# A change to a kernel

A Trainium2 kernel in Tile for eight cores. Each change is traced through the code before it is run; then its result is given, and at the end why.

## The inputs

From the reference program:

~~~python
kernel_name = 'mk_adj_ffn_d1_adj_r2_a4f6fe'
~~~

The reference program's inputs, by name, type and shape, before any split over the cores:

~~~text
x: bfloat16 [32, 256, 128]
adj: bfloat16 [256, 256]
L0_gnn_W1: bfloat16 [256, 128]
L0_gnn_b1: bfloat16 [256]
L0_gnn_g1: bfloat16 [256]
L0_gnn_be1: bfloat16 [256]
L0_gnn_W2: bfloat16 [128, 256]
L0_gnn_b2: bfloat16 [128]
L0_gnn_g2: bfloat16 [128]
L0_gnn_be2: bfloat16 [128]
L0_ffn_Wg: bfloat16 [128, 8]
L0_ffn_bg: bfloat16 [8]
L0_ffn_W1: bfloat16 [8, 128, 256]
L0_ffn_b1: bfloat16 [8, 256]
L0_ffn_W2: bfloat16 [8, 256, 128]
L0_ffn_b2: bfloat16 [8, 128]
~~~

## The kernel

This version passes the check below.

~~~python
import concourse.bass as bass
import concourse.tile as tile
from concourse import library_config, mybir
from concourse.replica_groups import (
    PhysicalAddress,
    logical_to_physical_core_id,
    get_dma_mask_from_physical,
)
ACT = mybir.ActivationFunctionType
ALU = mybir.AluOpType
AX = mybir.AxisListType
F32 = mybir.dt.float32
BF16 = mybir.dt.bfloat16
PE = mybir.EngineType.PE
ACTE = mybir.EngineType.Activation
DVE = mybir.EngineType.DVE
POOL = mybir.EngineType.Pool
SP = mybir.EngineType.SP
EPS = 1e-5
E, D, H, P = 8, 128, 256, 128
def input_shard_spec():
    return {"x": (("core_a", "core_b", "hbm"), None, None)}
def kernel(tc: tile.TileContext, ins: dict, outs: list) -> None:
    nc = tc.nc
    out = outs[0]
    x = ins["x"]
    groups = [list(range(8))]
    GT = ((0, 1), (2, 3), (4, 5), (6, 7))
    SENDERS = (((1, 8),), ((1, 8),), ((1, 8),), ((1, 4), (4, 8)))
    with (
        tc.sbuf_pool(name="const", bufs=1) as cp,
        tc.sbuf_pool(name="work", bufs=1) as wp,
        tc.sbuf_pool(name="hbuf", bufs=5) as hp,
        tc.psum_pool(name="pacc", bufs=1) as pa,
    ):
        a_sb = cp.tile([P, 2, 256], BF16, name="a_sb")
        nc.scalar.dma_start(out=a_sb[:], in_=ins["adj"].rearrange("(p c) m -> p c m", c=2))
        x_sb = cp.tile([P, 8, D], BF16, name="x_sb")
        xh = [x_sb[:, 4 * h:4 * h + 4] for h in range(2)]
        for hf in range(2):
            nc.sync.dma_start(
                out=xh[hf].rearrange("p (b c) d -> p b c d", c=2),
                in_=x[2 * hf:2 * hf + 2].rearrange("b (p c) d -> p b c d", c=2),
            )
        gw1 = cp.tile([P, 2, D], BF16, name="gw1")
        nc.sync.dma_start(out=gw1[:], in_=ins["L0_gnn_W1"].rearrange("(k h) d -> h k d", k=2))
        gw2 = cp.tile([P, H], BF16, name="gw2")
        nc.sync.dma_start(out=gw2[:], in_=ins["L0_gnn_W2"][:, :])
        grow = cp.tile([6, P], BF16, name="grow")
        nc.sync.dma_start(out=grow[0:2], in_=ins["L0_gnn_g1"].rearrange("(k h) -> k h", k=2))
        nc.sync.dma_start(out=grow[2:4], in_=ins["L0_gnn_be1"].rearrange("(k h) -> k h", k=2))
        nc.sync.dma_start(out=grow[4:5], in_=ins["L0_gnn_g2"].rearrange("(o d) -> o d", o=1))
        nc.sync.dma_start(out=grow[5:6], in_=ins["L0_gnn_be2"].rearrange("(o d) -> o d", o=1))
        w1v = ins["L0_ffn_W1"].rearrange("e d h -> d e h")
        wg = cp.tile([P, E], BF16, name="wg")
        nc.sync.dma_start(out=wg[:], in_=ins["L0_ffn_Wg"][:, :])
        fw1 = cp.tile([P, E * H], BF16, name="fw1")
        nc.sync.dma_start(out=fw1[:].rearrange("d (e h) -> d e h", e=E), in_=w1v)
        fr0 = cp.tile([P, E * H], BF16, name="fr0")
        nc.sync.dma_start(out=fr0[:].rearrange("d (e h) -> d e h", e=E), in_=w1v[0:1].to_broadcast([P, E, H]))
        bgb = cp.tile([P, E], BF16, name="bgb")
        nc.sync.dma_start(out=bgb[:], in_=ins["L0_ffn_bg"].rearrange("(o e) -> o e", o=1).to_broadcast([P, E]))
        fw2 = cp.tile([P, E, 2, D], BF16, name="fw2")
        nc.sync.dma_start(out=fw2[:], in_=ins["L0_ffn_W2"].rearrange("e (k h) d -> h e k d", k=2))
        fb2 = cp.tile([P, D], BF16, name="fb2")
        nc.gpsimd.memset(fb2[:], 0.0)
        for r in range(2):
            nc.sync.dma_start(out=fb2[r:P:32], in_=ins["L0_ffn_b2"][4 * r:4 * r + 4])
        o_sb = [wp.tile([P, len(g) * D], BF16, name=f"o_sb{i}") for i, g in enumerate(GT)]
        gout = [wp.tile([P, 8, len(g) * D], BF16, name=f"gout{i}") for i, g in enumerate(GT)]
        with tc.manual_schedule(engines={PE, ACTE, DVE, POOL}):
            _body(tc, nc, ins, cp, wp, hp, pa, groups, GT, o_sb, a_sb, x_sb, xh, gw1, gw2, grow, wg, bgb, fw1, fr0, fw2, fb2)
        ov = out.rearrange("(r b) (p c) d -> p r b (c d)", r=8, c=2)
        with tc.collective(replica_groups=groups, shared_outs=[g[:] for g in gout], sems=len(GT) + 1) as cc:
            for arm in tc.SwitchCoreId([POOL, SP]):
                rank = arm.logical % 8
                if rank == 0:
                    phys = [logical_to_physical_core_id(arm.logical + r, arm.node_id_4) for r in range(8)]
                    num = [bin(get_dma_mask_from_physical(p, arm.pa.phys)).count("1") for p in phys]
                    cc.wait_entry_barrier(synchronizes=[g[:] for g in gout])
                    for g in range(len(GT)):
                        nc.sync.dma_start(out=ov[:, 0, g], in_=o_sb[g][:])
                        for h, (lo, hi) in enumerate(SENDERS[g]):
                            cc.wait_inc(cc.sems[g + h], sum(num[lo:hi]), acquire=[gout[g][:, lo:hi]])
                            nc.sync.dma_start(out=ov[:, lo:hi, g], in_=gout[g][:, lo:hi])
                else:
                    tgt = logical_to_physical_core_id(arm.logical - rank, arm.node_id_4)
                    pa0 = PhysicalAddress.from_phys(tgt, node_id=arm.node_id_4)
                    mask = get_dma_mask_from_physical(arm.pa.phys, tgt)
                    for g in range(len(GT)):
                        cc.remote_dma(
                            gout[g][:, rank], o_sb[g][:], remote_sem=cc.sems[g + (g == 3 and rank >= 4)],
                            pid=pa0.pnc, routing_id=pa0.rid, dma_engine_mask=mask,
                        )
def _body(tc, nc, ins, cp, wp, hp, pa, groups, GT, o_sb, a_sb, x_sb, xh, gw1, gw2, grow, wg, bgb, fw1, fr0, fw2, fb2):
    ones = cp.tile([P, P], F32, name="ones")
    nc.vector.memset(ones[:], 1.0)
    ones_bf = cp.tile([P, P], BF16, name="ones_bf")
    nc.vector.memset(ones_bf[:], 1.0)
    eps_t = cp.tile([P, 1], F32, name="eps_t")
    nc.vector.memset(eps_t[:], EPS)
    junk1 = cp.tile([P, 1], F32, name="junk1")
    nc.scalar.activation(junk1[:], eps_t[:], ACT.Abs_reciprocal_sqrt)
    ident_f = cp.tile([P, P], F32, name="ident_f")
    nc.gpsimd.affine_select(out=ident_f[:], in_=ones[:], pattern=[[-1, P]], compare_op=ALU.is_equal, fill=0.0, base=0, channel_multiplier=1)
    ident = cp.tile([P, P], BF16, name="ident")
    nc.gpsimd.affine_select(out=ident[:], in_=ones_bf[:], pattern=[[-1, P]], compare_op=ALU.is_equal, fill=0.0, base=0, channel_multiplier=1)
    mhalf = cp.tile([P, 4], F32, name="mhalf")
    nc.vector.memset(mhalf[:], -0.5)
    st_c = wp.tile([P, 8], F32, name="st_c")
    sg = wp.tile([P, 8], F32, name="sg")
    u_c = wp.tile([P, 4], F32, name="u_c")
    rsum = wp.tile([P, 2, 4], F32, name="rsum")
    for z in (st_c, sg, u_c, rsum):
        nc.vector.memset(z[:], 0.0)
    def rowsel(K, name):
        t = cp.tile([8 * K, K], F32, name=name)
        nc.vector.tensor_reduce(out=t[:], in_=ident_f[0:8 * K, 0:8 * K].rearrange("p (r j) -> p j r", j=K), axis=AX.X, op=ALU.add)
        return t
    s8 = rowsel(8, "s8")
    sel1 = cp.tile([64, 4], F32, name="sel1")
    s4 = rowsel(4, "s4")
    sel2 = cp.tile([32, 2], F32, name="sel2")
    s2 = wp.tile([64, 2], F32, name="s2")
    nc.vector.tensor_reduce(out=s2[:, 0:1], in_=s8[:, 0:4], axis=AX.X, op=ALU.add)
    nc.vector.tensor_reduce(out=s2[:, 1:2], in_=s8[:, 4:6], axis=AX.X, op=ALU.add)
    nc.vector.tensor_scalar_mul(sel1[:, 1:4:2], s8[:, 6:8], 0.125)
    nc.vector.tensor_scalar_mul(s4[:, 0:2], s4[:, 0:2], 1.0 / 16)
    nc.vector.tensor_scalar_mul(sel1[:, 0:4:2], s2[:], 1.0 / 8192)
    nc.vector.scalar_tensor_tensor(out=sel2[:], in0=s4[:, 2:4], scalar=1.0 / 8192, in1=s4[:, 0:2], op0=ALU.mult, op1=ALU.add)
    xn2 = [wp.tile([P, len(g), D], BF16, name=f"xn2_{i}") for i, g in enumerate(GT)]
    for t in xn2:
        nc.gpsimd.memset(t[:, :, 0:1], 1.0)
    msk = [wp.tile([P, len(g), P], BF16, name=f"mask{i}") for i, g in enumerate(GT)]
    st1 = wp.tile([8, P], F32, name="st1")
    gat1 = wp.tile([64, P], F32, name="gat1")
    st2 = wp.tile([4, P], F32, name="st2")
    gat2 = wp.tile([32, P], F32, name="gat2")
    bank0 = pa.tile([P, 4, D], F32, name="bank0")
    bank1 = pa.tile([P, 2, D], F32, name="bank1")
    bankz = pa.tile([P, 2 * D + 8 * E], F32, name="bankz")
    zps = bankz[:, 2 * D:].rearrange("p (t e) -> p t e", t=8)
    where = {2: (bank0, 0), 3: (bank0, 1), 4: (bank0, 2), 5: (bank0, 3), 0: (bank1, 0), 1: (bank1, 1), 6: (bankz, 0), 7: (bankz, 1)}
    bank0f = bank0[:].rearrange("p t d -> p (t d)")
    bank1f = bank1[:].rearrange("p t d -> p (t d)")
    def toks(ts):
        b, i = where[ts[0]]
        f = b[:] if b is bankz else b[:].rearrange("p t d -> p (t d)")
        return f[:, i * D:(i + len(ts)) * D]
    def tok(t):
        return toks((t,))
    def warm(n, cols=512, dst=None):
        dst = bank0f if dst is None else dst
        for _ in range(n):
            nc.tensor.matmul(dst[:, 0:cols], lhsT=ones_bf[:], rhs=ones_bf[:].unsqueeze(1).to_broadcast([P, cols // P, P]), start=True, stop=True, skip_group_check=True)
    def resid(t, n, first):
        nc.tensor.matmul(toks(tuple(range(t, t + n))), lhsT=ident[:], rhs=x_sb[:, t:t + n], start=first, stop=False, skip_group_check=True)
    with tc.psum_pool(name="p1", bufs=1) as pp:
        def sm(shape, dt, name):
            return pp.tile(shape, dt, name=name, tag="s", bufs=1)
        def hb(shape, dt, name):
            return pp.tile(shape, dt, name=name, tag="h", bufs=4)
        mv = [wp.tile([P, 4, 2], F32, name=f"mv{h}") for h in range(2)]
        rstd = [wp.tile([P, 4], F32, name=f"rstd{h}") for h in range(2)]
        nm = [wp.tile([P, 4], F32, name=f"nm{h}") for h in range(2)]
        xs = [[wp.tile([P, D], BF16, name=f"xs{h}_{i}") for i in range(4)] for h in range(2)]
        lns = [wp.tile([P, 4, 6], F32, name=f"lns{h}") for h in range(2)]
        def bns(h, i):
            nc.vector.bn_stats(out=lns[h][:, i], in_=xh[h][:, i])
        def bna(h):
            for i in range(4):
                nc.vector.bn_aggr(out=mv[h][:, i], in_=lns[h][:, i])
        def ln1_rstd(h):
            nc.scalar.activation(rstd[h][:], mv[h][:, :, 1], ACT.Abs_reciprocal_sqrt, bias=eps_t[:, 0:1])
        def ln1_nm(h):
            nc.vector.scalar_tensor_tensor(out=nm[h][:], in0=mv[h][:, :, 0], scalar=-1.0, in1=rstd[h][:], op0=ALU.mult, op1=ALU.mult)
        def ln1_tile(h, i, eng):
            sc = rstd[h][:, i:i + 1]
            if eng == ACTE:
                nc.scalar.activation(xs[h][i][:], xh[h][:, i], ACT.Identity, bias=nm[h][:, i:i + 1], scale=sc)
            else:
                (nc.vector if eng == DVE else nc.gpsimd).tensor_scalar(out=xs[h][i][:], in0=xh[h][:, i], scalar1=mv[h][:, i, 0:1], scalar2=sc, op0=ALU.subtract, op1=ALU.mult)
        warm(7)
        a0 = wp.tile([P, 2, 256], BF16, name="a0")
        nc.gpsimd.affine_select(out=a0[:], in_=a_sb[:], pattern=[[1, 2], [-1, 256]], compare_op=ALU.not_equal, fill=0.0, base=0, channel_multiplier=2)
        cm = cp.tile([P, P], BF16, name="cm")
        nc.gpsimd.tensor_scalar(out=cm[:], in0=ident_f[:], scalar1=1.0 / P, scalar2=None, op0=ALU.subtract)
        gwt = wp.tile([P, 4, P], BF16, name="gwt")
        gwf = wp.tile([P, 4, P], F32, name="gwf")
        rs = wp.tile([P, 2], F32, name="rs")
        ajunk = wp.tile([P, 512], BF16, name="ajunk")
        ajunk2 = wp.tile([P, 256], BF16, name="ajunk2")
        for i in range(4):
            bns(0, i)
        nc.scalar.activation(ajunk[:, 0:256], a_sb[:, 0], ACT.Identity, accum_out=rs[:, 0:1])
        nc.scalar.activation(ajunk2[:], a_sb[:, 1], ACT.Identity, accum_out=rs[:, 1:2])
        bna(0)
        ln1_rstd(0)
        bns(1, 0)
        bns(1, 1)
        ps_cs = sm([P, 2], F32, "ps_cs")
        av = a0[:].rearrange("p c (q k) -> p c k q", k=2)
        for c in range(2):
            for c2 in range(2):
                nc.tensor.matmul(ps_cs[:, c:c + 1], lhsT=av[:, c2, c], rhs=ones_bf[:, 0:1], start=(c2 == 0), stop=(c2 == 1))
        deg = wp.tile([P, 2], F32, name="deg")
        nc.vector.tensor_add(deg[:], rs[:], ps_cs[:])
        dinv = wp.tile([P, 2], F32, name="dinv")
        nc.scalar.activation(dinv[:], deg[:], ACT.Abs_reciprocal_sqrt, bias=ones[:, 0:1])
        for m in msk:
            nc.gpsimd.memset(m[:], 0.0)
        ps_w = hb([P, 2, P], BF16, "ps_w")
        for k in range(2):
            nc.tensor.transpose(ps_w[:, k], gw1[:, k], ident[:])
        warm(2, 256)
        ln1_nm(0)
        ln1_tile(0, 0, DVE)
        dd = [wp.tile([P, P], BF16, name=f"dd{c}") for c in range(2)]
        for c in range(2):
            nc.vector.tensor_scalar(out=dd[c][:], in0=ident[:], scalar1=dinv[:, c:c + 1], scalar2=None, op0=ALU.mult)
        nc.scalar.copy(gwt[:, 0:2], ps_w[:])
        ln1_tile(0, 3, ACTE)
        for i in range(2, 4):
            bns(1, i)
        bna(1)
        ln1_tile(0, 1, DVE)
        ln1_tile(0, 2, DVE)
        nc.scalar.copy(gwf[:, 0], gwt[:, 0])
        aw = a_sb[:].rearrange("p c (q k) -> p c k q", k=2)
        ps_at = [hb([P, 2, P], F32, f"ps_at{c}") for c in range(2)]
        at = [wp.tile([P, 256], BF16, name=f"at{c}") for c in range(2)]
        for c in range(2):
            for c2 in range(2):
                nc.tensor.matmul(ps_at[c][:, c2], lhsT=aw[:, c2, c], rhs=dd[c2][:], start=True, stop=(c2 != c))
                if c2 == c:
                    nc.tensor.matmul(ps_at[c][:, c2], lhsT=ident[:], rhs=dd[c2][:], start=False, stop=True)
            nc.scalar.activation(at[c][:].rearrange("p (k q) -> p k q", k=2), ps_at[c][:], ACT.Identity, scale=dinv[:, c:c + 1])
            if c == 0:
                ln1_rstd(1)
        ln1_nm(1)
        ps_gw = sm([P, 14], F32, "ps_gw")
        nc.tensor.matmul(ps_gw[:, 0:6], lhsT=grow[:], rhs=ident[0:6, 0:6], start=True, stop=True)
        nc.tensor.matmul(ps_gw[:, 6:14], lhsT=cm[:], rhs=wg[:], start=True, stop=True)
        aggT = wp.tile([P, 4, 256], BF16, name="aggT")
        gb = wp.tile([P, 14], F32, name="gb")
        ps_agg = [hb([P, 256], F32, f"ps_agg{b}") for b in range(4)]
        ps_h = [[None, None], [None, None]]
        s12 = wp.tile([P, 2, 6], F32, name="s12")
        def agg(b):
            for c in range(2):
                nc.tensor.matmul(ps_agg[b][:], lhsT=xs[b // 2][2 * (b % 2) + c][:], rhs=at[c][:], start=(c == 0), stop=(c == 1))
        def agg_out(b):
            if b % 2 == 0:
                nc.scalar.activation(aggT[:, b], ps_agg[b][:], ACT.Identity, accum_out=sg[:, b:b + 1])
            else:
                nc.vector.tensor_scalar(out=aggT[:, b], in0=ps_agg[b][:], scalar1=1.0, scalar2=0.0, op0=ALU.mult, op1=ALU.add, accum_out=sg[:, b:b + 1])
        def h1(q):
            for k in (1, 0):
                ps_h[k][q] = hb([P, 512], F32, f"ps_h{k}{q}")
                nc.tensor.matmul(ps_h[k][q][:], lhsT=gwt[:, k], rhs=aggT[:, 2 * q:2 * q + 2].rearrange("p b n -> p (b n)"), start=True, stop=True)
        def h1_stat(q):
            nc.scalar.activation(ajunk[:], ps_h[0][q][:], ACT.Square, accum_out=st_c[:, 4 + q:5 + q])
            nc.vector.bn_stats(out=s12[:, q], in_=ps_h[1][q][:])
        agg(0)
        ln1_tile(1, 3, ACTE)
        agg_out(0)
        agg(1)
        ln1_tile(1, 0, DVE)
        ln1_tile(1, 1, DVE)
        ln1_tile(1, 2, DVE)
        agg_out(1)
        nc.vector.tensor_copy(gb[:], ps_gw[:])
        agg(2)
        agg(3)
        agg_out(2)
        agg_out(3)
        h1(0)
        h1_stat(0)
        h1(1)
        h1_stat(1)
        nc.vector.bn_aggr(out=st_c[:, 6:8], in_=s12[:].rearrange("p a s -> p (a s)"))
        nc.vector.scalar_tensor_tensor(out=st_c[:, 7:8], in0=st_c[:, 6:7], scalar=st_c[:, 6:7], in1=st_c[:, 7:8], op0=ALU.mult, op1=ALU.add)
        ps_s1 = sm([8, P], F32, "ps_s1")
        nc.tensor.matmul(ps_s1[:], lhsT=sg[:], rhs=gwf[:, 0], start=True, stop=False)
        warm(4, 256)
        nc.tensor.matmul(ps_s1[:], lhsT=st_c[:], rhs=ident_f[:], start=False, stop=True)
        nc.vector.tensor_copy(st1[:], ps_s1[:])
        with tc.collective(replica_groups=groups, shared_outs=[gat1[:]], sems=1) as cc:
            inc = cc.remote_dma_broadcast_einops(gat1[:], st1[:], remote_sem=cc.sems[0], repeat="R p f -> S (R p) f")
            cc.wait_inc(cc.sems[0], inc, acquire=[gat1[:]])
        fw1p = wp.tile([P, E * H], BF16, name="fw1p")
        wgc = wp.tile([P, 2 * E], BF16, name="wgc")
        nc.vector.tensor_copy(wgc[:, 0:E], gb[:, 6:14])
        ng = wp.tile([P, 5], F32, name="ng")
        nc.vector.tensor_scalar_mul(ng[:], gb[:, 0:5], -1.0)
        nc.vector.tensor_copy(ng[:, 1:2], gb[:, 1:2])
        nc.vector.tensor_tensor(out=wgc[:, E:], in0=gb[:, 6:14], in1=wgc[:, 0:E], op=ALU.subtract)
        nc.vector.tensor_tensor(out=fw1p[:, 0:1024], in0=fw1[:, 0:1024], in1=fr0[:, 0:1024], op=ALU.subtract)
        ps_wx = [bank1f.bitcast(BF16), bank0f.bitcast(BF16)]
        for k in range(2):
            nc.tensor.transpose(ps_wx[0][:, k * P:(k + 1) * P], gw2[:, k * P:(k + 1) * P], ident[:])
        nc.scalar.copy(gwt[:, 2:4].rearrange("p k d -> p (k d)"), ps_wx[0][:, 0:2 * P])
        nc.gpsimd.tensor_copy(gwf[:, 2:4], gwt[:, 2:4])
        xTr = wp.tile([P, 8, P], BF16, name="xTr")
        for t in range(8):
            nc.tensor.transpose(ps_wx[1][:, t * P:(t + 1) * P], x_sb[:, t], ident[:])
        nc.scalar.copy(xTr[:].rearrange("p t d -> p (t d)"), ps_wx[1])
        resid(6, 2, True)
        def zadd(t, lhsT):
            for j in range(2):
                nc.tensor.matmul(zps[:, t], lhsT=lhsT, rhs=wgc[:, j * E:(j + 1) * E], start=False, stop=False, skip_group_check=True)
        warm(2, 256, bank1f[:, 0:2 * D])
        def bn_head(ps, n, gam, name):
            v = wp.tile([P, n], F32, name=name + "v")
            if n == 1:
                nc.vector.tensor_scalar(out=v[:], in0=ps[:, 0:1], scalar1=ps[:, 0:1], scalar2=ps[:, 1:2], op0=ALU.mult, op1=ALU.subtract)
            else:
                nc.scalar.activation(v[:], ps[:, 0:n], ACT.Square)
                nc.vector.tensor_sub(v[:], v[:], ps[:, n:2 * n])
            r = wp.tile([P, n], F32, name=name + "r")
            nc.scalar.activation(r[:], v[:], ACT.Abs_reciprocal_sqrt, bias=eps_t[:, 0:1], scale=-1.0)
            gm = wp.tile([P, n], F32, name=name + "g")
            nc.vector.tensor_tensor(out=gm[:], in0=ps[:, 0:n], in1=gam, op=ALU.mult)
            return r, gm
        ps_g1 = sm([P, 4], F32, "ps_g1")
        nc.tensor.matmul(ps_g1[:], lhsT=gat1[:], rhs=sel1[:], start=True, stop=True)
        r1, gm1 = bn_head(ps_g1, 2, ng[:, 0:2], "b1")
        sc1 = wp.tile([P, 2], F32, name="sc1")
        t0 = wp.tile([P, 1], F32, name="t0")
        nt1 = wp.tile([P, 1], F32, name="nt1")
        nc.vector.tensor_mul(sc1[:], r1[:], gb[:, 0:2])
        nc.vector.scalar_tensor_tensor(out=t0[:], in0=r1[:, 0:1], scalar=gm1[:, 0:1], in1=gb[:, 2:3], op0=ALU.mult, op1=ALU.add)
        nc.vector.scalar_tensor_tensor(out=nt1[:], in0=r1[:, 1:2], scalar=gm1[:, 1:2], in1=gb[:, 3:4], op0=ALU.mult, op1=ALU.subtract)
        rl = [[wp.tile([P, 512], BF16, name=f"rl{k}{q}") for q in range(2)] for k in range(2)]
        nc.scalar.activation(rl[0][0][:], ps_h[0][0][:], ACT.Relu, bias=t0[:], scale=sc1[:, 0:1])
        nc.vector.tensor_scalar(out=rl[1][0][:], in0=ps_h[1][0][:], scalar1=sc1[:, 1:2], scalar2=nt1[:], op0=ALU.mult, op1=ALU.max)
        nc.scalar.activation(rl[0][1][:], ps_h[0][1][:], ACT.Relu, bias=t0[:], scale=sc1[:, 0:1], accum_out=rsum[:, 0, 2:3])
        nc.vector.scalar_tensor_tensor(out=rl[1][1][:], in0=ps_h[1][1][:], scalar=sc1[:, 1:2], in1=nt1[:].to_broadcast([P, 512]), op0=ALU.mult, op1=ALU.max, accum_out=rsum[:, 1, 2:3])
        for t in range(8):
            zadd(t, xTr[:, t])
        warm(5, 256, bank1f[:, 0:2 * D])
        ps_o = [hb([P, 512], F32, f"ps_o{q}") for q in range(2)]
        for q in range(2):
            for k in range(2):
                nc.tensor.matmul(ps_o[q][:], lhsT=gwt[:, 2 + k], rhs=rl[k][q][:], start=(k == 0), stop=(k == 1))
        so = wp.tile([P, 6], F32, name="so")
        nc.vector.bn_stats(out=so[:], in_=ps_o[0][:])
        nc.scalar.activation(ajunk[:], ps_o[1][:], ACT.Square, accum_out=u_c[:, 3:4])
        nc.vector.bn_aggr(out=u_c[:, 0:2], in_=so[:])
        nc.vector.scalar_tensor_tensor(out=u_c[:, 1:2], in0=u_c[:, 0:1], scalar=u_c[:, 0:1], in1=u_c[:, 1:2], op0=ALU.mult, op1=ALU.add)
        ps_s2 = sm([4, P], F32, "ps_s2")
        for k in range(2):
            nc.tensor.matmul(ps_s2[:], lhsT=rsum[:, k], rhs=gwf[:, 2 + k], start=(k == 0), stop=False)
        warm(1, 256, bank1f[:, 0:2 * D])
        nc.tensor.matmul(ps_s2[:], lhsT=u_c[:], rhs=ident_f[:], start=False, stop=True)
        nc.vector.tensor_copy(st2[:], ps_s2[:])
        with tc.collective(replica_groups=groups, shared_outs=[gat2[:]], sems=1) as cc:
            inc = cc.remote_dma_broadcast_einops(gat2[:], st2[:], remote_sem=cc.sems[0], repeat="R p f -> S (R p) f")
            cc.wait_inc(cc.sems[0], inc, acquire=[gat2[:]])
        nc.gpsimd.load_library(library_config._reserved_10)
        nc.vector.tensor_tensor(out=fw1p[:, 1024:], in0=fw1[:, 1024:], in1=fr0[:, 1024:], op=ALU.subtract)
        nc.sync.dma_start(out=fw1p[0:1, :], in_=ins["L0_ffn_b1"].rearrange("(o e) h -> o (e h)", o=1))
        resid(0, 2, True)
        resid(2, 4, True)
        wm = hb([P, 512], F32, "wm")
        warm(2, 256, wm[:])
        ps_g2 = sm([P, 2], F32, "ps_g2")
        nc.tensor.matmul(ps_g2[:], lhsT=gat2[:], rhs=sel2[:], start=True, stop=True)
        warm(6, 512, wm[:])
        r2, gm2 = bn_head(ps_g2, 1, ng[:, 4:5], "b2")
        sc2 = wp.tile([P, 1], F32, name="sc2")
        t2 = wp.tile([P, 1], F32, name="t2")
        nc.vector.scalar_tensor_tensor(out=t2[:], in0=r2[:], scalar=gm2[:], in1=gb[:, 5:6], op0=ALU.mult, op1=ALU.add)
        nc.vector.tensor_mul(sc2[:], r2[:], gb[:, 4:5])
        yT = [wp.tile([P, 256], BF16, name=f"yT{i}") for i in range(4)]
        def ymake(i):
            src = ps_o[i // 2][:, (i % 2) * 256:(i % 2) * 256 + 256]
            if i != 2:
                nc.scalar.activation(yT[i][:], src, ACT.Identity, bias=t2[:], scale=sc2[:])
            else:
                nc.vector.tensor_scalar(out=yT[i][:], in0=src, scalar1=sc2[:], scalar2=t2[:], op0=ALU.mult, op1=ALU.add)
        def yadd(i):
            for c in range(2):
                nc.tensor.matmul(tok(2 * i + c), lhsT=yT[i][:, c * P:(c + 1) * P], rhs=ident[:], start=False, stop=False, skip_group_check=True)
            for c in range(2):
                zadd(2 * i + c, yT[i][:, c * P:(c + 1) * P])
        mv2 = [wp.tile([P, len(g), 2], F32, name=f"mv2_{i}") for i, g in enumerate(GT)]
        rs2 = [wp.tile([P, len(g)], F32, name=f"rs2_{i}") for i, g in enumerate(GT)]
        ln2 = [wp.tile([P, len(g), 6], F32, name=f"ln2_{i}") for i, g in enumerate(GT)]
        def st_bn(g, lo, hi):
            for i in range(lo, hi):
                nc.vector.bn_stats(out=ln2[g][:, i], in_=tok(GT[g][i]))
        def st_ag(g):
            for i in range(len(GT[g])):
                nc.vector.bn_aggr(out=mv2[g][:, i], in_=ln2[g][:, i])
        ymake(0)
        ymake(2)
        yadd(0)
        yadd(2)
        ymake(1)
        ymake(3)
        yadd(1)
        st_bn(0, 0, 2)
        for i in range(2):
            nc.vector.bn_aggr(out=mv2[0][:, i], in_=ln2[0][:, i])
            nc.scalar.activation(rs2[0][:, i:i + 1], mv2[0][:, i, 1:2], ACT.Abs_reciprocal_sqrt, bias=eps_t[:, 0:1])
        nc.scalar.activation(junk1[:], eps_t[:], ACT.Gelu)
        yadd(3)
        warm(3, 512, wm[:])
    with tc.psum_pool(name="p2", bufs=1, reuse_waits="tile") as pp:
        def sm(shape, dt, name):
            return pp.tile(shape, dt, name=name, tag="t", bufs=1)
        xT = [wp.tile([P, len(g) * P], BF16, name=f"xT{i}") for i, g in enumerate(GT)]
        maskT = [wp.tile([P, len(g) * P], BF16, name=f"maskT{i}") for i, g in enumerate(GT)]
        mbc = [wp.tile([P, E, len(g) * P], BF16, name=f"mbc{i}") for i, g in enumerate(GT)]
        def ve_add(g):
            ve[g] = wp.tile([P, len(GT[g])], F32, name=f"ve{g}")
            nc.vector.tensor_scalar_add(ve[g][:], mv2[g][:, :, 1], EPS)
        def rs_pool(g):
            nc.gpsimd.tensor_tensor(out=rs2[g][:], in0=ve[g][:], in1=mhalf[:, 0:len(GT[g])], op=ALU.pow)
        top, sco, ve = {}, {}, {}
        def gate_score(g, part):
            n, t = len(GT[g]), GT[g][0]
            if part == 0:
                sco[g] = wp.tile([P, n, E], F32, name=f"sco{g}")
                if g == 0:
                    for i in range(n):
                        nc.vector.scalar_tensor_tensor(out=sco[g][:, i], in0=zps[:, t + i], scalar=rs2[g][:, i:i + 1], in1=bgb[:], op0=ALU.mult, op1=ALU.add)
                else:
                    nc.vector.tensor_tensor(out=sco[g][:], in0=zps[:, t:t + n], in1=rs2[g][:].unsqueeze(2).to_broadcast([P, n, E]), op=ALU.mult)
            else:
                nc.vector.tensor_tensor(out=sco[g][:], in0=sco[g][:], in1=bgb[:].unsqueeze(1).to_broadcast([P, n, E]), op=ALU.add)
        def gate_max(g):
            n = len(GT[g])
            top[g] = wp.tile([P, n, 8], F32, name=f"top{g}")
            for i in range(n):
                nc.vector.max(out=top[g][:, i], in_=sco[g][:, i])
        def gate_top(g):
            n = len(GT[g])
            nc.vector.tensor_tensor(
                out=msk[g][:].rearrange("p n (q s) -> p n q s", s=32)[:, :, :, 0:2], in0=sco[g][:].rearrange("p n (r q) -> p n q r", r=2),
                in1=top[g][:, :, 1:2].unsqueeze(3).to_broadcast([P, n, 4, 2]), op=ALU.is_ge)
        def gate_T(g):
            n = len(GT[g])
            ps_m = sm([P, n, P], BF16, f"ps_m{g}")
            for i in range(n):
                nc.tensor.transpose(ps_m[:, i], msk[g][:, i], ident[:])
            return ps_m
        def mask_bc(g, e):
            n, p = len(GT[g]) * P, 32 * (e % 4) + e // 4
            if e < NPOOL[g]:
                nc.gpsimd.partition_broadcast(mbc[g][:, e], maskT[g][p:p + 1, :], channels=P)
            else:
                nc.sync.dma_start(out=mbc[g][:, e], in_=maskT[g][p:p + 1, :].unsqueeze(1).to_broadcast([1, P, n]))
        def bias2(g):
            for i in range(len(GT[g])):
                nc.tensor.matmul(tok(GT[g][i]), lhsT=maskT[g][:, i * P:(i + 1) * P], rhs=fb2[:], start=False, stop=False, skip_group_check=True)
        steps = []
        for g, ts in enumerate(GT):
            w = 1 if len(ts) == 4 else 2
            steps += [(g, tuple(range(e, e + w))) for e in range(0, E, w)]
        PRE = (11, 12, 15)
        hgs, hms, pss, xcp = {}, {}, {}, []
        def up(s):
            g, es = steps[s]
            ps1 = pss[s]
            n = 512 // len(es)
            pv = ps1[:].rearrange("p a f -> p (a f)").rearrange("p (j k n) -> p j k n", k=2, n=n)
            for j, e in enumerate(es):
                for k in range(2):
                    nc.tensor.matmul(pv[:, j, k], lhsT=fw1p[:, e * H + k * P:e * H + (k + 1) * P], rhs=hms[s][:, j] if s in PRE else xT[g][:], start=True, stop=True)
        def mul(s):
            g, es = steps[s]
            n = 512 // len(es)
            if s in PRE:
                hms[s] = hp.tile([P, len(es), n], BF16, name="xm", tag="xm", bufs=len(PRE))
                nc.vector.tensor_tensor(
                    out=hms[s][:], in0=xT[g][:].unsqueeze(1).to_broadcast([P, len(es), n]), in1=mbc[g][:, es[0]:es[-1] + 1], op=ALU.mult)
                return
            hm = hp.tile([P, 1024], BF16, name="hm", tag="hm", bufs=16)
            m = mbc[g][:, es[0]:es[-1] + 1]
            nc.vector.tensor_tensor(
                out=hm[:].rearrange("p (j k n) -> p j k n", k=2, n=n), in0=hgs[s][:].rearrange("p (j k n) -> p j k n", k=2, n=n),
                in1=m.unsqueeze(2).to_broadcast([P, len(es), 2, n]), op=ALU.mult)
            hms[s] = hm[:].rearrange("p (j k n) -> p j k n", k=2, n=n)
        def down(s):
            g, es = steps[s]
            for i in range(len(GT[g])):
                for j, e in enumerate(es):
                    for k in range(2):
                        nc.tensor.matmul(tok(GT[g][i]), lhsT=hms[s][:, j, k, i * P:(i + 1) * P], rhs=fw2[:, e, k], start=False, stop=(e == E - 1 and k == 1), skip_group_check=True)
        def ln2_norm(g, i):
            nc.vector.tensor_scalar(out=xn2[g][:, i, 1:], in0=tok(GT[g][i])[:, 1:], scalar1=mv2[g][:, i, 0:1], scalar2=rs2[g][:, i:i + 1], op0=ALU.subtract, op1=ALU.mult)
        def ln2_T(g):
            n = len(GT[g])
            ps_x = sm([P, n, P], BF16, f"ps_x{g}")
            for i in range(n):
                nc.tensor.transpose(ps_x[:, i], xn2[g][:, i], ident[:])
            return ps_x
        vcopy, acopy = nc.vector.tensor_copy, nc.scalar.copy
        XC = (vcopy, vcopy, acopy, vcopy)
        MC = (vcopy, vcopy, vcopy, acopy)
        NPOOL = (4, 3, 4, 3)
        pend = {}
        def up_alloc(s):
            if s not in pss:
                pss[s] = pp.tile([P, 2, 512], F32, name=f"ps1_{s}", tag="b", bufs=2)
        def gelu(s):
            hg = hp.tile([P, 1024], BF16, name="hg", tag="hg", bufs=16)
            nc.scalar.activation(hg[:], pss[s][:].rearrange("p a f -> p (a f)"), ACT.Gelu)
            hgs[s] = hg
            if s in PRE:
                n = 512 // len(steps[s][1])
                hms[s] = hg[:].rearrange("p (j k n) -> p j k n", k=2, n=n)
        def evac(i):
            nc.scalar.copy(o_sb[i][:], toks(GT[i]))
        order = (
            "b10 n00 n01 b11 T0 sa0 xc0 ag1 mx0 up0 ve1 b20 pow1 tp0 b30 mT0 b21 ge0 up1 b31 ag2 mc0 ve2 n11 mk05 "
            "ge1 pow2 up2 sa1 n10 mk04 sb1 ag3 mk01 bias0 sa2 ge2 T1 mx1 mk07 up3 sb2 mk02 tp1 xc1 mx2 mk06 n20 "
            "mk00 mT1 ge3 up4 mc1 mk03 ve3 tp2 mk13 mu0 bias1 pow3 ge4 mT2 up5 mk15 mu1 mk11 dn0 mk16 ge5 mc2 n30 "
            "mk10 up6 mk17 mu2 mk12 dn1 mk27 ge6 mu3 mk22 dn2 mk14 mk21 sa3 n21 dn3 mk25 mu4 mk20 T2 up7 ev0 mk26 "
            "sb3 mu5 xc2 dn4 mk24 ge7 mx3 up8 tp3 dn5 mu7 ge8 mT3 up9 mu6 mc3 dn7 mu8 ge9 mk30 mk34 dn6 n31 mk23 "
            "mk33 up10 mu11 ev1 mk32 mk37 mu9 T3 up11 mk31 ge10 mk36 xc3 dn8 mu12 mk35 ge11 bias2 mu10 up12 dn9 "
            "ge12 up13 dn10 ge13 mu15 up14 dn11 mu13 ge14 up15 dn12 ev2 mu14 ge15 bias3 dn13 dn14 dn15 ev3 "
        )
        up_alloc(0)
        for tok_ in order.split():
            k = tok_.rstrip("0123456789")
            a = tok_[len(k):]
            if k in ("up", "ge", "mu", "dn"):
                s = int(a)
                if k == "up":
                    up_alloc(s)
                    up(s)
                elif k == "ge":
                    gelu(s)
                elif k == "mu":
                    mul(s)
                else:
                    down(s)
                continue
            g = int(a[0]) if a else 0
            if k == "b":
                st_bn(g, int(a[1]), int(a[1]) + 1)
            elif k == "ag":
                st_ag(g)
            elif k == "ve":
                ve_add(g)
            elif k == "pow":
                rs_pool(g)
            elif k == "n":
                ln2_norm(g, int(a[1]))
            elif k == "T":
                pend[k, g] = ln2_T(g)
            elif k == "xc":
                XC[g](xT[g][:].rearrange("p (i f) -> p i f", i=len(GT[g])), pend["T", g][:])
            elif k in ("sa", "sb"):
                gate_score(g, 0 if k == "sa" else 1)
            elif k == "mx":
                gate_max(g)
            elif k == "tp":
                gate_top(g)
            elif k == "mT":
                pend[k, g] = gate_T(g)
            elif k == "mc":
                MC[g](maskT[g][:].rearrange("p (i f) -> p i f", i=len(GT[g])), pend["mT", g][:])
            elif k == "bias":
                bias2(g)
            elif k == "mk":
                mask_bc(g, int(a[1]))
            elif k == "ev":
                evac(g)
~~~

## The check

Each version is built for the chip and then run in the instruction-level simulator with its race detector on. The run must end, and the outputs must be finite and agree with the reference within bounds. A version can fail by a data race, a semaphore race, a deadlock, NaN or inf, wrong values, a read of memory that it has not written, or a refusal by the build. The simulator fills memory that was never written with NaN and refuses most reads of bytes that still belong to an earlier tile. Tile gives a tile its slot at its first write; tiles of one tag take their slots in the order in which the code first writes them, while other ready work may be reordered; a deadlock over slots is found when the kernel is built.

## Change 1, to the kernel above

~~~diff
--- before.py
+++ after.py
@@ -373,16 +373,16 @@
         nc.vector.scalar_tensor_tensor(out=t2[:], in0=r2[:], scalar=gm2[:], in1=gb[:, 5:6], op0=ALU.mult, op1=ALU.add)
         nc.vector.tensor_mul(sc2[:], r2[:], gb[:, 4:5])
         yT = [wp.tile([P, 256], BF16, name=f"yT{i}") for i in range(4)]
-        def ymake(i):
-            src = ps_o[i // 2][:, (i % 2) * 256:(i % 2) * 256 + 256]
-            if i != 2:
-                nc.scalar.activation(yT[i][:], src, ACT.Identity, bias=t2[:], scale=sc2[:])
+        def ymake(i, lo, hi, eng):
+            o, c = yT[i][:, lo:hi], (i % 2) * 256
+            if eng == ACTE:
+                nc.scalar.activation(o, ps_o[i // 2][:, c + lo:c + hi], ACT.Identity, bias=t2[:], scale=sc2[:])
             else:
-                nc.vector.tensor_scalar(out=yT[i][:], in0=src, scalar1=sc2[:], scalar2=t2[:], op0=ALU.mult, op1=ALU.add)
-        def yadd(i):
-            for c in range(2):
+                nc.vector.tensor_scalar(out=o, in0=ps_o[i // 2][:, c + lo:c + hi], scalar1=sc2[:], scalar2=t2[:], op0=ALU.mult, op1=ALU.add)
+        def yadd(i, cs=(0, 1)):
+            for c in cs:
                 nc.tensor.matmul(tok(2 * i + c), lhsT=yT[i][:, c * P:(c + 1) * P], rhs=ident[:], start=False, stop=False, skip_group_check=True)
-            for c in range(2):
+            for c in cs:
                 zadd(2 * i + c, yT[i][:, c * P:(c + 1) * P])
         mv2 = [wp.tile([P, len(g), 2], F32, name=f"mv2_{i}") for i, g in enumerate(GT)]
         rs2 = [wp.tile([P, len(g)], F32, name=f"rs2_{i}") for i, g in enumerate(GT)]
@@ -393,19 +393,28 @@
         def st_ag(g):
             for i in range(len(GT[g])):
                 nc.vector.bn_aggr(out=mv2[g][:, i], in_=ln2[g][:, i])
-        ymake(0)
-        ymake(2)
-        yadd(0)
-        yadd(2)
-        ymake(1)
-        ymake(3)
-        yadd(1)
-        st_bn(0, 0, 2)
-        for i in range(2):
+        def ln2_norm(g, i):
+            nc.vector.tensor_scalar(out=xn2[g][:, i, 1:], in0=tok(GT[g][i])[:, 1:], scalar1=mv2[g][:, i, 0:1], scalar2=rs2[g][:, i:i + 1], op0=ALU.subtract, op1=ALU.mult)
+        def stat0(i):
             nc.vector.bn_aggr(out=mv2[0][:, i], in_=ln2[0][:, i])
             nc.scalar.activation(rs2[0][:, i:i + 1], mv2[0][:, i, 1:2], ACT.Abs_reciprocal_sqrt, bias=eps_t[:, 0:1])
+        ymake(0, 0, P, ACTE)
+        ymake(2, 0, 2 * P, DVE)
+        yadd(0, (0,))
+        ymake(0, P, 2 * P, ACTE)
+        yadd(2)
+        ymake(3, 0, P, DVE)
+        yadd(0, (1,))
+        ymake(1, 0, 2 * P, ACTE)
+        yadd(3, (0,))
+        st_bn(0, 0, 1)
+        stat0(0)
+        yadd(1)
+        st_bn(0, 1, 2)
+        stat0(1)
         nc.scalar.activation(junk1[:], eps_t[:], ACT.Gelu)
-        yadd(3)
+        ln2_norm(0, 0)
+        ymake(3, P, 2 * P, DVE)
         warm(3, 512, wm[:])
     with tc.psum_pool(name="p2", bufs=1, reuse_waits="tile") as pp:
         def sm(shape, dt, name):
@@ -455,52 +464,47 @@
         def bias2(g):
             for i in range(len(GT[g])):
                 nc.tensor.matmul(tok(GT[g][i]), lhsT=maskT[g][:, i * P:(i + 1) * P], rhs=fb2[:], start=False, stop=False, skip_group_check=True)
-        steps = []
-        for g, ts in enumerate(GT):
-            w = 1 if len(ts) == 4 else 2
-            steps += [(g, tuple(range(e, e + w))) for e in range(0, E, w)]
-        PRE = (11, 12, 15)
+        steps = [(0, (i,), tuple(range(e, e + 4))) for i in range(2) for e in range(0, E, 4)]
+        steps += [(g, (0, 1), (e, e + 1)) for g in range(1, 4) for e in range(0, E, 2)]
+        PRE = (8, 13, 15)
         hgs, hms, pss, xcp = {}, {}, {}, []
         def up(s):
-            g, es = steps[s]
+            g, ts, es = steps[s]
             ps1 = pss[s]
             n = 512 // len(es)
             pv = ps1[:].rearrange("p a f -> p (a f)").rearrange("p (j k n) -> p j k n", k=2, n=n)
             for j, e in enumerate(es):
                 for k in range(2):
-                    nc.tensor.matmul(pv[:, j, k], lhsT=fw1p[:, e * H + k * P:e * H + (k + 1) * P], rhs=hms[s][:, j] if s in PRE else xT[g][:], start=True, stop=True)
+                    nc.tensor.matmul(pv[:, j, k], lhsT=fw1p[:, e * H + k * P:e * H + (k + 1) * P], rhs=hms[s][:, j] if s in PRE else xT[g][:, ts[0] * P:ts[0] * P + n], start=True, stop=True)
         def mul(s):
-            g, es = steps[s]
+            g, ts, es = steps[s]
             n = 512 // len(es)
             if s in PRE:
                 hms[s] = hp.tile([P, len(es), n], BF16, name="xm", tag="xm", bufs=len(PRE))
                 nc.vector.tensor_tensor(
-                    out=hms[s][:], in0=xT[g][:].unsqueeze(1).to_broadcast([P, len(es), n]), in1=mbc[g][:, es[0]:es[-1] + 1], op=ALU.mult)
+                    out=hms[s][:], in0=xT[g][:, ts[0] * P:ts[0] * P + n].unsqueeze(1).to_broadcast([P, len(es), n]), in1=mbc[g][:, es[0]:es[-1] + 1, ts[0] * P:ts[0] * P + n], op=ALU.mult)
                 return
             hm = hp.tile([P, 1024], BF16, name="hm", tag="hm", bufs=16)
-            m = mbc[g][:, es[0]:es[-1] + 1]
+            m = mbc[g][:, es[0]:es[-1] + 1, ts[0] * P:ts[0] * P + n]
             nc.vector.tensor_tensor(
                 out=hm[:].rearrange("p (j k n) -> p j k n", k=2, n=n), in0=hgs[s][:].rearrange("p (j k n) -> p j k n", k=2, n=n),
                 in1=m.unsqueeze(2).to_broadcast([P, len(es), 2, n]), op=ALU.mult)
             hms[s] = hm[:].rearrange("p (j k n) -> p j k n", k=2, n=n)
         def down(s):
-            g, es = steps[s]
-            for i in range(len(GT[g])):
+            g, ts, es = steps[s]
+            for i, t in enumerate(ts):
                 for j, e in enumerate(es):
                     for k in range(2):
-                        nc.tensor.matmul(tok(GT[g][i]), lhsT=hms[s][:, j, k, i * P:(i + 1) * P], rhs=fw2[:, e, k], start=False, stop=(e == E - 1 and k == 1), skip_group_check=True)
-        def ln2_norm(g, i):
-            nc.vector.tensor_scalar(out=xn2[g][:, i, 1:], in0=tok(GT[g][i])[:, 1:], scalar1=mv2[g][:, i, 0:1], scalar2=rs2[g][:, i:i + 1], op0=ALU.subtract, op1=ALU.mult)
-        def ln2_T(g):
-            n = len(GT[g])
-            ps_x = sm([P, n, P], BF16, f"ps_x{g}")
-            for i in range(n):
-                nc.tensor.transpose(ps_x[:, i], xn2[g][:, i], ident[:])
+                        nc.tensor.matmul(tok(GT[g][t]), lhsT=hms[s][:, j, k, i * P:(i + 1) * P], rhs=fw2[:, e, k], start=False, stop=(e == E - 1 and k == 1), skip_group_check=True)
+        def ln2_T(g, tiles=(0, 1)):
+            ps_x = sm([P, len(tiles), P], BF16, f"ps_x{g}_{tiles[0]}")
+            for i in tiles:
+                nc.tensor.transpose(ps_x[:, i - tiles[0]], xn2[g][:, i], ident[:])
             return ps_x
         vcopy, acopy = nc.vector.tensor_copy, nc.scalar.copy
-        XC = (vcopy, vcopy, acopy, vcopy)
-        MC = (vcopy, vcopy, vcopy, acopy)
-        NPOOL = (4, 3, 4, 3)
+        XC = (vcopy, vcopy, vcopy, acopy)
+        MC = (vcopy, vcopy, vcopy, vcopy)
+        NPOOL = (4, 3, 4, 4)
         pend = {}
         def up_alloc(s):
             if s not in pss:
@@ -510,18 +514,19 @@
             nc.scalar.activation(hg[:], pss[s][:].rearrange("p a f -> p (a f)"), ACT.Gelu)
             hgs[s] = hg
             if s in PRE:
-                n = 512 // len(steps[s][1])
+                n = 512 // len(steps[s][2])
                 hms[s] = hg[:].rearrange("p (j k n) -> p j k n", k=2, n=n)
         def evac(i):
             nc.scalar.copy(o_sb[i][:], toks(GT[i]))
         order = (
-            "b10 n00 n01 b11 T0 sa0 xc0 ag1 mx0 up0 ve1 b20 pow1 tp0 b30 mT0 b21 ge0 up1 b31 ag2 mc0 ve2 n11 mk05 "
-            "ge1 pow2 up2 sa1 n10 mk04 sb1 ag3 mk01 bias0 sa2 ge2 T1 mx1 mk07 up3 sb2 mk02 tp1 xc1 mx2 mk06 n20 "
-            "mk00 mT1 ge3 up4 mc1 mk03 ve3 tp2 mk13 mu0 bias1 pow3 ge4 mT2 up5 mk15 mu1 mk11 dn0 mk16 ge5 mc2 n30 "
-            "mk10 up6 mk17 mu2 mk12 dn1 mk27 ge6 mu3 mk22 dn2 mk14 mk21 sa3 n21 dn3 mk25 mu4 mk20 T2 up7 ev0 mk26 "
-            "sb3 mu5 xc2 dn4 mk24 ge7 mx3 up8 tp3 dn5 mu7 ge8 mT3 up9 mu6 mc3 dn7 mu8 ge9 mk30 mk34 dn6 n31 mk23 "
-            "mk33 up10 mu11 ev1 mk32 mk37 mu9 T3 up11 mk31 ge10 mk36 xc3 dn8 mu12 mk35 ge11 bias2 mu10 up12 dn9 "
-            "ge12 up13 dn10 ge13 mu15 up14 dn11 mu13 ge14 up15 dn12 ev2 mu14 ge15 bias3 dn13 dn14 dn15 ev3 "
+            "b10 Tt0 n01 xt0 b11 up0 ag1 b21 y3 Tt1 ve1 ge0 up1 b20 pow1 sa0 ag2 mx0 xt1 ge1 tp0 ve2 n11 "
+            "mT0 pow2 up2 n10 mc0 sa1 mk02 mk05 ge2 T1 sb1 sa2 up3 mx1 xc1 mk01 mk06 tp1 sb2 bias0 mx2 ge3 mT1 "
+            "mk00 up4 mk07 tp2 mc1 n20 mk03 mk04 mT2 n21 ge4 bias1 mk10 up5 mc2 mk15 mu0 mk21 T2 bias2 mk24 ge5 "
+            "b31 up6 mk20 b30 mk26 xc2 dn0 mk11 mu2 ge6 mk16 mk12 up7 ag3 mu8 mk13 dn2 ve3 mu1 ge7 pow3 mk27 up8 "
+            "mu3 mk17 dn1 ge8 sa3 sb3 mk14 dn3 mx3 n30 up10 mk25 tp3 ev0 mu4 up9 mu5 mT3 dn4 ge9 mc3 n31 dn5 mk36 "
+            "mk32 mu7 ge10 mk33 T3 mk37 up11 mu6 mk22 mk34 dn7 xc3 mk23 ge11 mk35 mu13 dn6 mk30 mu10 up12 ev1 "
+            "mk31 mu9 up13 ge12 mu11 dn8 dn10 ge13 mu12 up14 mu15 dn11 ge14 dn9 up15 mu14 ev2 dn13 ge15 dn12 dn14 "
+            "dn15 bias3 ev3 "
         )
         up_alloc(0)
         for tok_ in order.split():
@@ -542,6 +547,12 @@
             g = int(a[0]) if a else 0
             if k == "b":
                 st_bn(g, int(a[1]), int(a[1]) + 1)
+            elif k == "y":
+                yadd(3, (1,))
+            elif k == "Tt":
+                pend[k, g] = ln2_T(0, (g,))
+            elif k == "xt":
+                XC[0](xT[0][:, g * P:(g + 1) * P], pend["Tt", g][:, 0])
             elif k == "ag":
                 st_ag(g)
             elif k == "ve":
~~~

### Trace

1. Hunks in order.
- `ymake(i, lo, hi, eng)` and `yadd(i, cs)` can now handle half of `yT[i]`, reading `ps_o` and writing `bank0`/`bank1`/`bankz`.
- The LN2 start in `p1` is reordered, with `stat0` per tile. `ln2_norm` is defined and first called there, and the second half of `yT[3]` is made there.
- `steps` become triples. Steps 0–3 cover one tile and four experts each, and 4–15 cover two tiles and two experts. `PRE` is (8, 13, 15).
- `up`, `mul` and `down` slice `xT`, `mbc` and tokens by `ts`.
- `ln2_T` takes `tiles` (tag "t", one slot). `XC`, `MC` and `NPOOL` change.
- `order` is new, with tokens `y`, `Tt` and `xt`.

2. `ymake` indices. `c = (i % 2) * 256`. Call (0, 0, 128) reads `ps_o[0][:, 0:128]`; (2, 0, 256) reads `ps_o[1][:, 0:256]`; (3, 0, 128) reads `ps_o[1][:, 256:384]`; (3, 128, 256) reads 384:512. (0, 128, 256) and (1, 0, 256) complete the set, so all four `yT` tiles are fully written.

3. Is every `yadd` half issued once, after its `ymake`? In `p1` come `yadd(0,(0,))`, `yadd(2)`, `yadd(0,(1,))`, `yadd(3,(0,))` and `yadd(1)`. Token 7 is left to `y3`, which calls `yadd(3, (1,))` after `ymake(3, P, 2 * P, DVE)`. The eight tokens each get one add and one `zadd`.

4. Has-written bits: the Trainium skill's PSUM page states that a start matmul clears the bits of its whole bank. The starts there are `resid(6, 2, True)`, `resid(0, 2, True)` and `resid(2, 4, True)`, all before any `yadd`. The later `warm` goes to `wm`, its own tile. A late `y3` on `bankz` therefore adds onto the token 7 residual and the x part of `zps`, with nothing cleared between.

5. Does token 7's statistics read come too early? `b31` stands long after `y3`, then `b30`, then `ag3`, `ve3`, `pow3`, `sa3`. Similarly `b10 b11 ag1 ve1 pow1 sa1 sb1` and `b21 b20 ag2 ve2 pow2 sa2 sb2` are in the needed sequence. `sa0` reads `zps` columns for tokens 0 and 1 after `stat0(0)` and `stat0(1)`. Every read has its writer ahead of it in the code.

6. `ln2_norm(0, 0)` reads `tok(0)`, `mv2[0][:, 0]` and `rs2[0][:, 0:1]`. `st_bn(0, 0, 1)` and `stat0(0)` precede it, and `yadd(0,(0,))` precedes those. `xn2` column 0 was set by the memset much earlier. Its operands are one PSUM tensor plus pointer scalars, legal for the Vector engine.

7. Must LN2 see a token before bias and down add to it? `ln2_norm(0, 0)` and `n01` precede `bias0`. `n11 n10` precede `bias1`; `n20 n21` precede `bias2`; `n30 n31` precede `dn13` and `bias3`. The sum is not polluted for any group.

8. Tag "t", one slot, walked through: `Tt0`/`xt0`, `Tt1`/`xt1`, `mT0`/`mc0`, `T1`/`xc1`, `mT1`/`mc1`, `mT2`/`mc2`, `T2`/`xc2`, `mT3`/`mc3`, `T3`/`xc3`. Each reader stands before the next writer. A middle case: `mT1 mk00 up4 mk07 tp2 mc1 n20 mk03 mk04 mT2`. `tp2`, needed by `mT2`, does not wait for `mT2` itself, so no loop forms.

9. Transposes by tile: `ln2_T(0, (1,))` builds `[P, 1, P]` and writes index `i - tiles[0]` = 0. `xt1` reads `pend["Tt", 1][:, 0]` into `xT[0][:, 128:256]`. `up0` and `up1` read columns 0:128 after `xt0`; `up2` and `up3` read 128:256 after `xt1`.

10. Shapes, first trip: step 0 is (0, (0,), (0..3)), `n` = 128, and `pv` is j=4, k=2, n=128, 1024 values. Each matmul output is 512 bytes and does not cross a bank. Middle trip, step 2: `mbc[0][:, 0:4, 128:256]` broadcasts to `[P, 4, 2, 128]`, and `down` uses i=0 with t=1, so token 1. Last trip, step 15: es (6, 7), n=256, `ts` (0, 1), columns 0:256. All slices fit `xT` and `mbc`, which are 256 wide.

11. Tag "b", two slots of two banks. Up to `up8` each write follows the gelu of the step two earlier. Then comes the swap: `ge7 ... up8 ... ge8 ... up10 ... up9 ... ge9 ... ge10 ... up11`. `up10` takes the slot freed by `ge7`, and `up9` the one freed by `ge8`. `up11` can take either after `ge9` and `ge10`. `up12` follows `ge11`. `up13` precedes `ge12`, yet only 12 and 13 are live then. `up14` follows `ge13` and `up15` follows `ge14`. Reordering 9 and 10 cannot block, since no gelu waits for a later `up`.

12. Could entering `p2` block? PSUM is 3 banks in `pa`, plus 5 in `p1` (1 + 4) or 5 in `p2` (1 + 4). The last `p1` readers of `ps_o` are the `ymake` calls, the latest on the Vector queue before `b10`. `up0` or `Tt0` waiting for them depends only on earlier work; `y3` reads `yT`, which is SBUF.

13. PRE steps: `mu8` needs `xc2 mk20 mk21`, all earlier, and `up8` follows. `mu13` needs `xc3 mk32 mk33`, then `up13`. `mu15` needs `mk36 mk37`, then `up15`. Tag "xm" has three slots for three tiles.

14. Other mul and mask pairs. `mu0` follows `mk02 mk01 mk00 mk03`; `mu1` has `mk05 mk06 mk07 mk04`; `mu2` and `mu3` share those. `mu4` has 10, 11; `mu5` 12, 13; `mu6` 14, 15; `mu7` 16, 17; `mu9` 22, 23; `mu10` 24, 25; `mu11` 26, 27; `mu12` 30, 31; `mu14` 34, 35. Each also follows its `ge`. All 32 masks appear once, each after its group's `mc`.

15. Does an evacuation miss an expert? `ev0` follows `dn0 dn2 dn1 dn3` and `bias0`. `ev1` follows `dn4 dn5 dn7 dn6`; `ev2` follows `dn8 dn10 dn11 dn9`; `ev3` follows `dn13 dn12 dn14 dn15 bias3`. Some adds come after a `stop`, but `start=False` still accumulates, because the stop flag has no effect on the bits by the same PSUM page.

16. Engine rules: `NPOOL` 4 for group 3 sends row 96 to Pool in SBUF; group 0 already broadcasts that row there. `MC` and `XC` use Vector and Scalar copies from PSUM to SBUF. Token parsing gives "y", "Tt", "xt" as distinct keys, and `steps[s][2]` is the expert tuple in `gelu`.

17. Weighing: no read precedes its write, no slot cycle appears, and the maths is unchanged. The riskiest new access is the late `y3` add into token 7, closed by `ymake(3, P, 2 * P, DVE)` ahead of it and `b31` behind it. The expected result is a pass.

Verdict before the run: it passes the check (chance of passing: 90 in 100).

### Result

The version passed the check.

## Why change 1 passed

A near version deadlocked:

~~~text
concourse.bass_interp.DeadlockException: Deadlock detected!
Core 0, ins I-517, BassTilePoolBoundary (release boundary of pool p1) from kernel.py::158 deadlocked waiting for instruction I-549, InstTensorScalarPtr from kernel.py::381 to complete in instruction I-517
Core 0, ins I-517, BassTilePoolBoundary (release boundary of pool p1) from kernel.py::158 deadlocked waiting for instruction I-3833, BassTileRelease from test.py::541 to start in instruction I-517
Core 0, ins I-518, BassTilePoolBoundary (alloc boundary of pool p2) from kernel.py::415 deadlocked waiting for instruction I-517, BassTilePoolBoundary (release boundary of pool p1) from kernel.py::158 to start in instruction I-518
[cut]
~~~

From that version to this one:

~~~diff
--- before.py
+++ after.py
@@ -394,4 +394,6 @@
             for i in range(len(GT[g])):
                 nc.vector.bn_aggr(out=mv2[g][:, i], in_=ln2[g][:, i])
+        def ln2_norm(g, i):
+            nc.vector.tensor_scalar(out=xn2[g][:, i, 1:], in0=tok(GT[g][i])[:, 1:], scalar1=mv2[g][:, i, 0:1], scalar2=rs2[g][:, i:i + 1], op0=ALU.subtract, op1=ALU.mult)
         def stat0(i):
             nc.vector.bn_aggr(out=mv2[0][:, i], in_=ln2[0][:, i])
@@ -412,4 +414,6 @@
         stat0(1)
         nc.scalar.activation(junk1[:], eps_t[:], ACT.Gelu)
+        ln2_norm(0, 0)
+        ymake(3, P, 2 * P, DVE)
         warm(3, 512, wm[:])
     with tc.psum_pool(name="p2", bufs=1, reuse_waits="tile") as pp:
@@ -493,6 +497,4 @@
                     for k in range(2):
                         nc.tensor.matmul(tok(GT[g][t]), lhsT=hms[s][:, j, k, i * P:(i + 1) * P], rhs=fw2[:, e, k], start=False, stop=(e == E - 1 and k == 1), skip_group_check=True)
-        def ln2_norm(g, i):
-            nc.vector.tensor_scalar(out=xn2[g][:, i, 1:], in0=tok(GT[g][i])[:, 1:], scalar1=mv2[g][:, i, 0:1], scalar2=rs2[g][:, i:i + 1], op0=ALU.subtract, op1=ALU.mult)
         def ln2_T(g, tiles=(0, 1)):
             ps_x = sm([P, len(tiles), P], BF16, f"ps_x{g}_{tiles[0]}")
@@ -518,5 +520,5 @@
             nc.scalar.copy(o_sb[i][:], toks(GT[i]))
         order = (
-            "n00 b10 Tt0 n01 xt0 b11 up0 Y3 ag1 b21 y3 Tt1 ve1 ge0 up1 b20 pow1 sa0 ag2 mx0 xt1 ge1 tp0 ve2 n11 "
+            "b10 Tt0 n01 xt0 b11 up0 ag1 b21 y3 Tt1 ve1 ge0 up1 b20 pow1 sa0 ag2 mx0 xt1 ge1 tp0 ve2 n11 "
             "mT0 pow2 up2 n10 mc0 sa1 mk02 mk05 ge2 T1 sb1 sa2 up3 mx1 xc1 mk01 mk06 tp1 sb2 bias0 mx2 ge3 mT1 "
             "mk00 up4 mk07 tp2 mc1 n20 mk03 mk04 mT2 n21 ge4 bias1 mk10 up5 mc2 mk15 mu0 mk21 T2 bias2 mk24 ge5 "
@@ -546,6 +548,4 @@
             if k == "b":
                 st_bn(g, int(a[1]), int(a[1]) + 1)
-            elif k == "Y":
-                ymake(3, P, 2 * P, DVE)
             elif k == "y":
                 yadd(3, (1,))
~~~

`ymake(3, P, 2 * P, DVE)` reads `ps_o[1]`, a tag "h" tile of pool `p1`, so `p1` cannot be released before it has run. The change issues it right after `ln2_norm(0, 0)`, before `tc.psum_pool(name="p2", ...)` opens. What remains for later, token `y3`, runs `yadd(3, (1,))`, which reads `yT[3]` in SBUF and adds into `bankz` of pool `pa`, so nothing after the boundary touches a `p1` tile.

The near version made this call from token `Y3`, inside `p2`, after `xt0`. Its message says that the release boundary of `p1` (I-517) waits for I-549, an `InstTensorScalarPtr`; the Vector branch of `ymake` is such a `tensor_scalar`. The alloc boundary of `p2` (I-518) waits for I-517. The return edge is cut off. Likely, with DVE under `tc.manual_schedule`, I-549 stood behind `xt0`, a `vcopy` that reads a `p2` tile and so needs I-518: a cycle.

The deciding rule, that a pool's release waits for the accessors of its tiles and the next pool on the same banks waits for that release, comes from the message. In the original kernel, `ymake(3)` was likewise called inside `p1`.

On a chip. No chip run of this version is shown, and a pass in the simulator leaves that open.

The trace in hindsight. The forecast was right. Step 12 decided it: it places the last `ymake` on the Vector queue before `b10` and sees that `y3` reads only SBUF. It leaves unsaid that a `ps_o` read issued after `xt0` would lock the two pools; the near run supplies that.
Step 4, "The starts there are `resid(6, 2, True)`, `resid(0, 2, True)` and `resid(2, 4, True)`", is false: `warm` on `bank0f` and `bank1f` also uses `start=True`, for example `warm(5, 256, bank1f[:, 0:2 * D])`. All of these precede the first `yadd` and none writes `bankz`, so its conclusion stands.
The pass settles the doubts over the two pools, the 9/10 swap on tag "b" and tag "t" for the simulator.

To carry over. When work is moved past the end of one PSUM pool into the next, check that no moved instruction still reads a tile of the closed pool, above all behind a same-engine instruction that needs the new pool.
